# A change to a kernel

A Trainium2 kernel in raw Bass. Each change is traced through the code before it is run; then its result is given, and at the end why.

## The inputs

From the reference program:

~~~python
kernel_name = 'mk_rec_standalone_d1_rec_r8_b88c2e'
~~~

The reference program's inputs, by name, type and shape:

~~~text
r_user: int32 [2048, 1]
r_item: int32 [2048, 3]
r_rec_his: int32 [2048, 200, 3]
L0_rec_table_user: float32 [6250, 64]
L0_rec_table_i1: float32 [1000, 32]
L0_rec_table_i2: float32 [1000, 32]
L0_rec_table_i3: float32 [1000, 32]
L0_rec_w_att1: float32 [36, 384]
L0_rec_b_att1: float32 [36]
L0_rec_w_att2: float32 [1, 36]
L0_rec_b_att2: float32 [1]
L0_rec_w1: float32 [200, 256]
L0_rec_b1: float32 [200]
L0_rec_a1: float32 [200]
L0_rec_g1: float32 [200]
L0_rec_be1: float32 [200]
L0_rec_w2: float32 [80, 200]
L0_rec_b2: float32 [80]
L0_rec_a2: float32 [80]
L0_rec_g2: float32 [80]
L0_rec_be2: float32 [80]
L0_rec_w3: float32 [1, 80]
L0_rec_b3: float32 [1]
~~~

## The kernel

This version passes the check below. Parts that the changes do not touch are left out, as marked.

~~~python
from contextlib import ExitStack
import concourse.bass as bass
from concourse import mybir
F32 = mybir.dt.float32
BF16 = mybir.dt.bfloat16
I32 = mybir.dt.int32
U32 = mybir.dt.uint32
ALU = mybir.AluOpType
ACT = mybir.ActivationFunctionType
AX = mybir.AxisListType
FEAT = (1, 2, 0)
def build(nc, r_user, r_item, r_his, table_user, table_i1, table_i2, table_i3, w_att1, b_att1,
          w_att2, b_att2, w1, b1, a1, g1, be1, w2, b2, a2, g2, be2, w3, b3, out):
    B, HIST, NF = r_his.shape
    V, D = table_i1.shape
    VU, DU = table_user.shape
    HID = w_att1.shape[0]
    H1, H2 = w1.shape[0], w2.shape[0]
    tables = (table_i1, table_i2, table_i3)
    E = NF * D
    EPS = 1e-8
    ROUND = 1.5 * 2.0 ** 23
    POS = HIST // 2
    POSP = 112
    HI, LO = 40, 25
    MID = LO // 2
    FAR = 2.0 ** 100
    HB = 8
    LP = LO + 1
    HJ, U, W = HB + NF * HI, NF * LP, NF * LO
    TILE, HALF = 128, 64
    TILES = B // TILE
    STEPS = 16
    SLOTS = 32
    PER = 16
    RING = 6
    MH = H1 // 2
    ROUNDS = ((0, 4), (4, 8), (8, 12), (12, 16), (16, 19), (19, 22), (22, 25))
    NR = len(ROUNDS)
    assert HI * LO == V and HJ <= 128 and STEPS * 8 == TILE and 2 * POS == HIST
    with ExitStack() as ctx:
        def sb(name, shape, dt=F32):
            return ctx.enter_context(nc.sbuf_tensor(name, shape, dt))
        def pb(name, shape, dt=F32):
            return ctx.enter_context(nc.psum_tensor(name, shape, dt))
        def sem(name):
            return ctx.enter_context(nc.semaphore(name))
        scoretab_flat = sb("scoretab", [128, 2 * NF * HALF * 3 * LO], BF16)
        scoretab = scoretab_flat[:, :].rearrange("p (h j b k v) -> p h j b k v", h=2, j=NF, b=HALF, k=3)
        scores_flat = sb("scores_b", [HJ, TILE * 3 * LO], BF16)
        scores_b = scores_flat[:, :].rearrange("p (b k v) -> p b k v", k=3, v=LO)
        wsum_ring = sb("wsum_ring", [128, 2, W, TILE // 4])
        weightsum = sb("weightsum", [128, 4, LO, TILE // 4])
        onehot_hi = sb("onehot_hi", [POSP, RING, PER, HJ], BF16)
        onehot_lo = sb("onehot_lo", [POS, 2, PER, NF, LP], BF16)
        scaled_lo = sb("scaled_lo", [POS, 2, PER, 3, U], BF16)
        hiT = sb("hiT", [128, 4, PER * POSP + 128 - POSP], BF16)
        score_j = sb("score_j", [POS, 2, PER, NF])
# ... lines 59 to 62 left out
        digits = sb("digits", [POS, 2, 2, 2 * HALF, NF, 2], BF16)
        far_rows = sb("far_rows", [1, 3, LO], BF16)
        far = sb("far", [HB, NF, LO], BF16)
        raw = sb("raw", [2 * HALF, POS * NF], I32)
        raw_f = sb("raw_f", [2 * HALF, POS * NF])
        digit_hi = sb("digit_hi", [2 * HALF, POS * NF], BF16)
        centre = sb("centre", [POS, 1])
        offset = sb("offset", [2 * HALF, 1])
        far_column = sb("far_column", [1, LO])
        digits_b = sb("digits_b", [2 * HALF, 2, POS * NF], BF16)
        iota_i = sb("iota_i", [POS, HI], I32)
# ... lines 74 to 77 left out
        minus_identb = sb("minus_identb", [128, 128], BF16)
        table_blk = sb("table_blk", [HJ, LO, NF, D])
        tableT = sb("tableT", [E + 1, LO, HJ])
        item_ids = sb("item_ids", [TILE, TILES, NF], I32)
        user_ids = sb("user_ids", [TILE, TILES], I32)
# ... lines 83 to 110 left out
        x1_rows = nc.dram_tensor("x1_rows", [MH, 2, B], F32).ap()
# ... lines 112 to 118 left out
        norm1 = tail1[:, 2 * B:4 * B].rearrange("p (m b) -> p m b", m=2)
        tail2 = wsum_ring[0:H2, :, :, :].rearrange("p a u b -> p (a u b)")
        x2, gate2 = tail2[:, 0:B], tail2[:, B:2 * B]
        norm2 = weightsum[0:H2, :, :, :].rearrange("p a l b -> p (a l b)")[:, 0:B]
        sel = pb("sel", [128, 4, 512])
        wsum_ps = pb("wsum_ps", [128, 2, 512])
        acc = pb("acc", [128, 512])
        misc = pb("misc", [128, 512])
# ... lines 127 to 182 left out
        def hi_first(j):
            return HB + j * HI
        def ring_slot(n):
            return n % 5 if n < STEPS - 1 else RING - 1
        def sums_before(k, n):
            return 2 * k - (8 if 5 <= n < STEPS - 1 else 10 if n < 5 else 2 * STEPS - 2)
        def ring_used(k, n):
            return not isinstance(k, int) or sums_before(k, n) > 0
        prologue = (["attw"] + [("tableT", i) for i in range(7)] + [("digit", 1, 0), ("digit", 0, 0), "item", "query",
                                                                    "w1T", "w1uT", "w2T"])
# ... lines 193 to 195 left out
        def bank(seq):
            b = sel[:, seq % 4, :] if isinstance(seq, int) and seq < len(prologue) else misc[:, :]
            return b, b.bitcast(BF16)
        def split_bank(first, r):
            banks = [acc[:, :], misc[:, :], wsum_ps[:, 0, :]] + [sel[:, i, :] for i in range(4)]
            n = ROUNDS[r][1] - ROUNDS[r][0]
            return (banks[r] if first else acc[:, :])[:, 0:n * TILE].rearrange("p (b l) -> p b l", l=n)
        FIN = ["finish", "layer1"]
        PARTS = 7
        FIN_SLOT = 9
        EVERY = {0: "item", 1: "query", 2: ("digit", 1, 1), 3: ("digit", 0, 1), FIN_SLOT + PARTS - 1: "finish",
                 FIN_SLOT + PARTS: "layer1", 19: "userT", 20: ("digit", 1, 0), 21: ("digit", 0, 0)}
        IN_FIRST = {s: w for s, w in EVERY.items() if w not in FIN}
        IN_LAST = {s: w for s, w in EVERY.items() if w not in ("item", "query", ("digit", 1, 0), ("digit", 0, 0))}
        def tasks_of(t):
            if isinstance(t, int) and t == 0:
                return IN_FIRST
            return IN_LAST if isinstance(t, int) and t == TILES - 1 else EVERY
        def tasks_start(t):
            if isinstance(t, int) and t == 0:
                return len(prologue)
            return (t - 1) * len(EVERY) + (len(prologue) + len(IN_FIRST))
        def task_before(t, slot):
            return tasks_start(t) + sorted(tasks_of(t)).index(slot)
        LAST_FIN = tasks_start(TILES - 1) + len(IN_LAST)
        ROWS = (0, 16, 32, 64, 96, 128)
        CHUNKS = len(ROWS) - 1
# ... lines 223 to 226 left out
        SPLIT_DONE = 3 * NR
        LAG = 5
        AHEAD = 2
        N_SMALL = 2 * NF + 1 + 3 + 8
        EARLY = 3
        RUN = 7
# ... lines 233 to 236 left out
        def _(sp):
            def await_ge(signal, value):
                sp.wait_ge(signal, value)
                if not isinstance(value, int):
                    sp.sem_inc(sp_passed, 1)
# ... lines 242 to 252 left out
            for j in range(NF):
                src = tables[FEAT[j]]
                sp.dma_start(table_blk[hi_first(j):hi_first(j) + HI, :, j, :],
                             src.rearrange("(h l) e -> h l e", l=LO)).then_inc(tables_in, 16)
            sp.wait_ge(far_made, 3)
            for j in range(NF):
# ... lines 259 to 261 left out
            def load_rows(h):
                await_ge(digits_b_ready, 2 * h)
                sp.dma_start(raw[:, :], his_rows[bass.ds(h * 2 * HALF, 2 * HALF), :]).then_inc(raw_in, 16)
            def turn_hi(t, n):
                k = t * STEPS + n
                await_ge(hi_ready, k + 1)
                await_ge(lo_rows_ready, k + 1)
                if not (isinstance(k, int) and k < 4):
                    await_ge(sel_full, 2 * k - 6)
                sp.dma_start(hiT[:, n % 4, 0:PER * POSP].rearrange("p (g l) -> p g l", g=PER),
                             onehot_hi[:, ring_slot(n), :, :].rearrange("p g h -> p (g h)"), transpose=True
                             ).then_inc(hiT_in[n % 4], 16)
            def place_scores(t, c):
# ... lines 275 to 278 left out
                else:
                    await_ge(sel_full, SLOTS * t - (SLOTS - b1 // 4))
                hb, rows = b0 // HALF, slice(b0 % HALF, b0 % HALF + b1 - b0)
                for j in range(NF):
                    r = slice(hi_first(j), hi_first(j) + HI)
                    sp.dma_start(scoretab[r, hb, j, rows, :, :].rearrange("p b k v -> p (b k v)"),
                                 scores_b[r, b0:b1, :, :].rearrange("p b k v -> p (b k v)")
                                 ).then_inc(scoretab_in[c], 16)
            def keep_x1(t):
                await_ge(task_copied, task_before(t + 1, FIN_SLOT + PARTS) + 1)
                sp.dma_start(x1_rows[:, :, bass.ds(t * TILE, TILE)], x1_tile[:, :, :]).then_inc(x1_out, 16)
            def tile(t, last=False):
                for n in range(STEPS):
                    if n == 14 and not last:
# ... lines 293 to 315 left out
            with sp.Fori(1, TILES - 1) as t:
                tile(t)
            tile(TILES - 1, last=True)
            sp.wait_ge(head_copied, 8)
            sp.dma_start(out.rearrange("(o b) -> o b", o=1), probs).then_inc(out_done, 16)
            sp.wait_ge(out_done, 16)
        @block.gpsimd
        def _(pool):
            n_step = [0]
            def await_ge(signal, value):
                pool.wait_ge(signal, value)
                if not isinstance(value, int):
                    pool.sem_inc(pool_passed, 1)
            def chain(ins):
                n_step[0] += 1
                ins.then_inc(pool_step, 1)
                pool.wait_ge(pool_step, n_step[0])
            def copy_item_ids(t, made):
                pool.tensor_copy(ids_now[:, 0:NF], ids_u[:, bass.ds(t, 1), 0:NF].rearrange("p o f -> p (o f)")
                                 ).then_inc(ids_ready, 1)
                await_ge(ids_ready, made)
            def gather_items(features):
                for j in features:
                    pool.indirect_dma_start(out=item_rows[:, j, :], out_offset=None, in_=tables[FEAT[j]],
                                            in_offset=bass.IndirectOffsetOnAxis(ap=ids_now[:, j:j + 1], axis=0)
                                            ).then_inc(item_rows_in, 16)
            def gather_users(t, made):
                pool.tensor_copy(ids_now[:, NF:NF + 1], ids_u[:, bass.ds(t, 1), NF:NF + 1].rearrange("p o f -> p (o f)")
                                 ).then_inc(ids_ready, 1)
                await_ge(ids_ready, made)
                pool.indirect_dma_start(out=user_rows[:, :], out_offset=None, in_=table_user,
                                        in_offset=bass.IndirectOffsetOnAxis(ap=ids_now[:, NF:NF + 1], axis=0)
                                        ).then_inc(user_rows_in, 16)
            def split(t, n):
                k = t * STEPS + n
                p2 = n % 2
                def twice(ap):
                    return ap.unsqueeze(2).to_broadcast([POS, PER, 2])
                pool.wait_ge(score_ready, 2 * k + 2)
                third = score_j[:, p2, :, 2]
# ... lines 356 to 363 left out
                pool.wait_ge(parts_step, 3 * k + 2)
                pool.tensor_tensor(score_r[:, :], score[:, :], parts[:, p2, :, 0, 0], ALU.subtract)
                pool.tensor_tensor(parts[:, p2, :, 1, :], twice(score[:, :]), parts[:, p2, :, 0, :], ALU.subtract
                                   ).then_inc(parts_step, 1)
                pool.wait_ge(parts_step, 3 * k + 3)
                pool.tensor_tensor(parts[:, p2, :, 2, :], twice(score_r[:, :]), parts[:, p2, :, 1, :], ALU.subtract
                                   ).then_inc(parts_ready, 1)
            def step(t, n, last=False):
                split(t, n)
                if n == 1 and not last:
                    await_ge(task_full, task_before(t, 0) + 1)
                    copy_item_ids(t + 2, 2 * t + 3)
                    gather_items((0,))
                if n == 2 and not last:
                    gather_items((1, 2))
                if n == 3:
                    if not (isinstance(t, int) and t == 0):
                        await_ge(task_full, tasks_start(t) - 2)
                    gather_users(t, 2 * t + (3 if last else 4))
            chain(pool.memset(identf[:, :], 0.0))
            chain(pool.affine_select(out=identf[:, :], in_=identf[:, :], compare_op=ALU.not_equal, fill=1.0,
                                     base=0, pattern=[[-1, 128]], channel_multiplier=1))
            pool.tensor_copy(identb[:, :], identf[:, :]).then_inc(const_ready, 1)
            pool.tensor_scalar(minus_identb[:, :], identf[:, :], -1.0, None, ALU.mult).then_inc(const_ready, 1)
            chain(pool.iota(iota_i[:, :], pattern=[[1, HI]], base=1, channel_multiplier=0))
            chain(pool.tensor_copy(iota_hi[:, :], iota_i[:, :]))
            chain(pool.iota(iota_i[:, 0:LP], pattern=[[1, LP]], base=-LO, channel_multiplier=0))
            chain(pool.tensor_copy(iota_lo[:, :], iota_i[:, 0:LP]))
            column = far_column[:, :]
            chain(pool.tensor_scalar(column, iota_lo[0:1, 0:LO], float(LO - MID), None, ALU.add))
            chain(pool.tensor_tensor(far_rows[:, 0, :], column, column, ALU.mult))
            pool.tensor_scalar(far_rows[:, 0, :], far_rows[:, 0, :], -FAR, None, ALU.mult).then_inc(far_made, 1)
            pool.tensor_scalar(far_rows[:, 1, :], column, 2.0 * FAR, None, ALU.mult).then_inc(far_made, 1)
            chain(pool.memset(ids_u[:, TILES:TILES + 1, :].bitcast(F32), 0.0))
            pool.sem_inc(const_ready, 1)
            await_ge(item_ids_in, 16)
            for c in range(NF + 1):
                rows = V if c < NF else VU
                src = item_ids[:, :, FEAT[c]] if c < NF else user_ids[:, :]
                if c == NF:
                    copy_item_ids(0, 1)
                    gather_items((0, 1, 2))
                    await_ge(user_ids_in, 16)
                chain(pool.tensor_copy(ids_raw[:, :], src))
                chain(pool.tensor_scalar(ids_neg[:, :], ids_raw[:, :], 0.0, float(rows), ALU.is_lt, ALU.mult))
                chain(pool.tensor_tensor(ids_f[:, :], ids_raw[:, :], ids_neg[:, :], ALU.add))
                chain(pool.tensor_scalar(ids_u[:, 0:TILES, c], ids_f[:, :], 0.0, float(rows - 1), ALU.max, ALU.min))
            await_ge(task_full, ITEM0)
            copy_item_ids(1, 2)
            gather_items((0, 1, 2))
            for n in range(STEPS):
                step(0, n)
            with pool.Fori(1, TILES - 1) as t:
                for n in range(STEPS):
                    step(t, n)
            for n in range(STEPS):
                step(TILES - 1, n, last=True)
        @block.tensor
        def _(pe):
            def await_ge(signal, value):
                pe.wait_ge(signal, value)
                if not isinstance(value, int):
                    pe.sem_inc(pe_passed, 1)
            def hi_columns(s4, g):
                return onehot_hi[0:POS, s4, g, :]
            def read_scores(t, s):
                k = t * SLOTS + s
                if s % 2 == 0:
                    pe.wait_ge(hiT_in[s // 2 % 4], 16 * (t * (STEPS // 4) + s // 8 + 1))
                if 4 * s in ROWS:
                    pe.wait_ge(scoretab_in[ROWS.index(4 * s)], (t + 1) * (NF * 16))
                if not (isinstance(k, int) and k < 2):
                    pe.wait_ge(score_ready, k - 1)
                for c in range(8):
                    b = (s % 16) * 4 + c // 2
                    o = sel[:, 2 * (s % 2) + c // 4, (c % 4) * W:(c % 4 + 1) * W].rearrange("p (j v) -> p j v", j=NF)
                    g = (s % 2) * 8 + c
                    rows = hiT[0:HJ, s // 2 % 4, g * POSP:g * POSP + 128]
                    for i in range(3):
                        mm = pe.matmul(o, rows, scoretab[0:HJ, s // 16, :, b, i, :],
                                       start=(i == 0), stop=(i == 2))
                mm.then_inc(sel_full, 1)
            def add_scores(t, s):
                k = t * SLOTS + s
                n = s // 2
                pe.wait_ge(scaled_ready, t * STEPS + n + 1)
                if not (isinstance(k, int) and k < 2):
                    pe.wait_ge(wsum_copied, k - 1)
                for b in range(4):
                    for i in range(6):
                        g = (s % 2) * 8 + 2 * b + i // 3
                        mm = pe.matmul(wsum_ps[:, s % 2, b * W:(b + 1) * W].rearrange("p (j v) -> p j v", j=NF),
                                       hi_columns(ring_slot(n), g),
                                       scaled_lo[:, n % 2, g, i % 3, :].rearrange("p (j v) -> p j v", j=NF)[:, :, 0:LO],
                                       start=(i == 0), stop=(i == 5))
                mm.then_inc(wsum_full, 1)
            def split_piece(r, piece, copied, first=False):
                o = split_bank(first, r)
                l0, l1 = ROUNDS[r]
                if piece in (1, 2):
                    await_ge(split_copied, copied)
                    mm = pe.matmul(o, minus_identb[:, :], scores_b[:, :, piece - 1, l0:l1], start=False,
                                   stop=(piece == 2), skip_group_check=True)
                else:
                    if piece != "rest" and not (isinstance(copied, int) and copied == 0):
                        await_ge(split_copied, copied)
                    mid = (l0 + l1) // 2
                    for lo in range(mid if piece == "rest" else l0, mid if piece == "first" else l1):
                        mm = pe.matmul(o[:, :, lo - l0], tableT[:, lo, :], queryT[:, :], start=(lo == l0), stop=False,
                                       skip_group_check=True)
                if piece != "first":
                    mm.then_inc(split_full, 1)
            def task(what, seq, t, part=0, parts_n=1):
                def share(items):
                    return items[part * len(items) // parts_n:(part + 1) * len(items) // parts_n]
                misc, misc_b = bank(seq)
                name = what if isinstance(what, str) else what[0]
                if isinstance(seq, int) and seq < len(prologue):
                    copied = {"query": ITEM0}.get(name, 0)
                    if max(copied, seq - 3) > 0:
                        await_ge(task_copied, max(copied, seq - 3))
                elif part == 0:
                    await_ge(task_copied, seq)
                if name == "attw":
                    await_ge(attw_ready, 3)
                    pe.matmul(misc[0:E, 0:1], wa[:, 0, :, :].rearrange("p j e -> p (j e)"), w2col[0:HID, E:E + 1],
                              start=True, stop=True)
                    pe.matmul(misc[0:E, 1:2], wa[:, 3, :, :].rearrange("p j e -> p (j e)"), w2col[0:HID, E:E + 1],
                              start=True, stop=True)
                    mm = pe.matmul(misc[0:E + 1, 2:E + 3], w2col[:, :], wd[:, :], start=True, stop=True)
                elif name == "tableT":
                    await_ge(tables_in, NF * 16)
                    for i in range(min(4, LO - 4 * what[1])):
                        lo = what[1] * 4 + i
                        mm = pe.transpose(misc[0:E, i * HJ:(i + 1) * HJ],
                                          table_blk[:, lo, :, :].rearrange("p j e -> p (j e)"), identf[0:HJ, 0:HJ])
                elif name == "w1T":
                    await_ge(small_in, 16 * N_SMALL)
                    for m in range(2):
                        for g in range(2):
                            i = g * 2 + m
                            mm = pe.transpose(misc[0:E, i * MH:(i + 1) * MH], w1_rows[:, m, g * E:(g + 1) * E],
                                              identf[0:MH, 0:MH])
                elif name == "w1uT":
                    for m in range(2):
                        mm = pe.transpose(misc[0:DU, m * MH:(m + 1) * MH], w1_rows[:, m, 2 * E:2 * E + DU],
                                          identf[0:MH, 0:MH])
                elif name == "w2T":
                    for m in range(2):
                        mm = pe.transpose(misc[0:MH, m * H2:(m + 1) * H2], w2_rows[:, m * MH:(m + 1) * MH],
                                          identf[0:H2, 0:H2])
                elif name == "digit":
                    hb, kind = what[2], what[1]
                    await_ge(digits_b_ready, (t * 2 + hb) * 2 + 2 - kind)
                    src = digits_b[:, kind, :].rearrange("p (l f) -> p f l", f=NF)
                    for j in range(NF):
                        mm = pe.transpose(misc_b[0:POS, 2 * j * HALF:(2 * j + 2) * HALF], src[:, FEAT[j], :], identb[:, :])
                elif name == "item":
                    await_ge(item_rows_in, (t + 1) * (NF * 16))
                    mm = pe.transpose(misc[0:E, 0:TILE], item_rows[:, :, :].rearrange("p j e -> p (j e)"),
                                      identf[:, :])
                elif name == "query":
                    if isinstance(t, int) and t == 0:
                        await_ge(mapq_ready, 1)
                    mm = pe.matmul(misc[0:E + 1, 0:TILE], mapq[:, :], item_now[:, :], start=True, stop=True)
                elif name == "finish":
                    if part == 0:
                        await_ge(weightsum_in, (t + 1) * (4 * NF * 16))
                    for lo in share(range(LO)):
                        mm = pe.matmul(misc[0:E, 0:TILE].rearrange("p (w b) -> p w b", w=4),
                                       table_blk[:, lo, :, :].rearrange("p j e -> p (j e)"),
                                       weightsum[0:HJ, :, lo, :], start=(lo == 0), stop=(lo == LO - 1))
                elif name == "userT":
                    await_ge(user_rows_in, (t + 1) * 16)
                    mm = pe.transpose(misc[0:DU, 0:TILE], user_rows[:, :], identf[:, :])
                elif name == "layer1":
                    items = item_prev[:, :]
                    if isinstance(t, int) and t >= TILES - 2:
                        items = item_last[:, :] if t == TILES - 2 else item_now[0:E, :]
                    for m in range(2):
                        o = misc[0:MH, m * TILE:(m + 1) * TILE]
                        pe.matmul(o, w1T[:, 0, m, :], items, start=True, stop=False)
                        pe.matmul(o, w1T[:, 1, m, :], browseT[:, :], start=False, stop=False)
                        mm = pe.matmul(o, w1T[0:DU, 2, m, :], userT[:, :], start=False, stop=True)
                if part == parts_n - 1:
                    mm.then_inc(task_full, 1)
            def slot(t, s, last=False):
                read_scores(t, s)
                here = tasks_of(t)
                if FIN_SLOT <= s < FIN_SLOT + PARTS:
                    end = FIN_SLOT + PARTS - 1
                    if end in here:
                        task("finish", task_before(t, end), t - 1, s - FIN_SLOT, PARTS)
                elif s in here:
                    what = here[s]
                    of = t
                    if what in ("item", "query", ("digit", 1, 0), ("digit", 0, 0)):
                        of = t + 1
                    elif what == "layer1":
                        of = t - 1
                    task(what, task_before(t, s), of)
                if s >= LAG:
                    add_scores(t, s - LAG)
                elif not (isinstance(t, int) and t == 0):
                    add_scores(t - 1, s - LAG + SLOTS)
                if s in split_at and not last:
                    r, piece = split_at[s]
                    if r == 0 and piece == "first":
                        await_ge(task_copied, task_before(t, 1) + 1)
                    split_piece(r, piece, SPLIT_DONE * (t + 1) + (3 * r + (piece if piece in (1, 2) else 0)))
            pe.wait_ge(const_ready, 1)
            for seq, what in enumerate(prologue):
                task(what, seq, 0)
            for stage in range(3):
                for r in range(NR):
                    if stage == 0 and r == 0:
                        await_ge(task_copied, QUERY0)
                    if stage == 0 and r == 3:
                        await_ge(task_copied, len(prologue))
                    if stage == 1 and r == 0:
                        pe.wait_ge(const_ready, 2)
                    split_piece(r, stage if stage else "all", NR * (stage - 1) + r + 1 if stage else 0, first=True)
            pe.wait_ge(split_copied, 3 * NR)
            for s in range(SLOTS):
                slot(0, s)
            with pe.Fori(0, (TILES - 2) // RUN) as run:
                for i in range(RUN):
                    for s in range(SLOTS):
                        slot(run * RUN + (i + 1), s)
            for s in range(SLOTS):
                slot(TILES - 1, s, last=True)
            for s in range(SLOTS - LAG, SLOTS):
                add_scores(TILES - 1, s)
            for i, what in enumerate(FIN):
                task(what, LAST_FIN + i, TILES - 1)
            for q in range(4):
                pe.wait_ge(y_ready, 2 * q + 2)
                for m in range(2):
                    mm = pe.matmul(sel[0:H2, q, :], w2T[:, m, :], norm1[:, m, q * 512:(q + 1) * 512],
                                   start=(m == 0), stop=(m == 1))
                mm.then_inc(head_full, 1)
            for q in range(4):
                pe.wait_ge(y_ready, 8 + q + 1)
                pe.wait_ge(head_copied, 4)
                pe.matmul(sel[0:1, q, :], w3T[:, :], norm2[:, q * 512:(q + 1) * 512],
                          start=True, stop=True).then_inc(head_full, 1)
        @block.scalar
        def _(act):
            act.dma_start(user_ids[:, :], r_user.rearrange("(t p) o -> p (t o)", p=TILE)).then_inc(user_ids_in, 16)
            n_small = 0
            for g in range(2):
                for j in range(NF):
                    act.dma_start(w1_rows[:, :, g * E + j * D:g * E + (j + 1) * D],
                                  w1.rearrange("(m p) k -> p m k", m=2)[:, :, g * E + FEAT[j] * D:g * E + (FEAT[j] + 1) * D]
                                  ).then_inc(small_in, 16)
                    n_small += 1
            act.dma_start(w1_rows[:, :, 2 * E:2 * E + DU], w1.rearrange("(m p) k -> p m k", m=2)[:, :, 2 * E:2 * E + DU]
                          ).then_inc(small_in, 16)
            act.dma_start(w2_rows, w2).then_inc(small_in, 16)
            act.dma_start(w3T[:, :], w3.rearrange("o h -> h o")).then_inc(small_in, 16)
            act.dma_start(b3s[:, :], b3.rearrange("(o h) -> o h", o=1)).then_inc(small_in, 16)
            n_small += 4
            for i, v in enumerate((b1, a1, g1, be1)):
                act.dma_start(par1[:, i, :], v.rearrange("(m p) -> p m", m=2)).then_inc(small_in, 16)
                n_small += 1
            for i, v in enumerate((b2, a2, g2, be2)):
                act.dma_start(par2[:, i:i + 1], v.rearrange("(p o) -> p o", o=1)).then_inc(small_in, 16)
                n_small += 1
            assert n_small == N_SMALL
            def copy_sums(t, s):
                act.wait_ge(wsum_full, t * SLOTS + s + 1)
                k = t * 4 + s // 8
                if s % 8 == 0 and not (isinstance(k, int) and k < 2):
                    act.wait_ge(weightsum_in, NF * 16 * (k - 1))
                act.activation(wsum_ring[:, (s // 8) % 2, :, 4 * (s % 8):4 * (s % 8) + 4]
                               .rearrange("p u b -> p b u"),
                               wsum_ps[:, s % 2, 0:4 * W].rearrange("p (b u) -> p b u", b=4), ACT.Copy
                               ).then_inc(wsum_copied, 1)
            def split_copy(r, stage, full, first=False):
                act.wait_ge(split_full, full)
                act.activation(scores_b[:, :, stage, slice(*ROUNDS[r])], split_bank(first, r), ACT.Copy
                               ).then_inc(split_copied, 1)
            def task(what, seq, t):
                misc, misc_b = bank(seq)
                act.wait_ge(task_full, seq + 1)
                name = what if isinstance(what, str) else what[0]
                if name == "attw":
                    act.activation(vcol[:, :], misc[0:E, 0:2], ACT.Copy).then_inc(vcol_ready, 1)
                    act.activation(mapq[0:E, E:E + 1], misc[0:E, 0:1], ACT.Copy)
                    ins = act.activation(mapq[E:E + 1, :], misc[E:E + 1, 2:E + 3], ACT.Copy)
                elif name == "tableT":
                    i = what[1]
                    w = min(4, LO - 4 * i)
                    ins = act.activation(tableT[0:E, 4 * i:4 * i + w, :].rearrange("p l h -> p (l h)"),
                                         misc[0:E, 0:w * HJ], ACT.Copy)
                elif name == "w1T":
                    ins = act.activation(w1T[:, 0:2, :, :].rearrange("p g m h -> p (g m h)"), misc[0:E, 0:4 * MH], ACT.Copy)
                elif name == "w1uT":
                    ins = act.activation(w1T[0:DU, 2, :, :].rearrange("p m h -> p (m h)"), misc[0:DU, 0:2 * MH], ACT.Copy)
                elif name == "w2T":
                    ins = act.activation(w2T[:, :, :].rearrange("p m h -> p (m h)"), misc[0:MH, 0:2 * H2], ACT.Copy)
                elif name == "digit":
                    kind, hb = what[1], what[2]
                    if not (isinstance(t, int) and t == 0):
                        if kind == 1:
                            act.wait_ge(hi_ready, (t - 1) * STEPS + 8 * hb + 8)
                        else:
                            act.wait_ge(lo_ready, (t - 1) * STEPS + 8 * hb + 8)
                    src = misc_b[0:POS, 0:2 * NF * HALF]
                    ins = act.activation(digits[:, hb, kind, :, :, :].rearrange("p g j d -> p j g d"),
                                         src.rearrange("p (j g) -> p j g", j=NF).unsqueeze(3)
                                         .to_broadcast([POS, NF, 2 * HALF, 2]), ACT.Copy)
                elif name == "item":
                    if not (isinstance(t, int) and t <= 1):
                        act.activation(item_prev[:, :], item_last[:, :], ACT.Copy).then_inc(item_kept, 1)
                        act.wait_ge(item_kept, 2 * t - 2)
                    if not (isinstance(t, int) and t == 0):
                        act.activation(item_last[:, :], item_now[0:E, :], ACT.Copy).then_inc(item_kept, 1)
                        act.wait_ge(item_kept, 2 * t - 1)
                    ins = act.activation(item_now[0:E, :], misc[0:E, 0:TILE], ACT.Copy)
                elif name == "query":
                    ins = act.activation(queryT[:, :], misc[0:E + 1, 0:TILE], ACT.Copy)
                elif name == "finish":
                    ins = act.activation(browseT[:, :], misc[0:E, 0:TILE], ACT.Copy)
                elif name == "userT":
                    ins = act.activation(userT[:, :], misc[0:DU, 0:TILE], ACT.Copy)
                elif name == "layer1":
                    direct = isinstance(t, int) and t >= TILES - 2
                    if direct:
                        act.wait_ge(scoretab_in[CHUNKS - 1], TILES * NF * 16)
                    for m in range(2):
                        o = x1[:, m, t * TILE:(t + 1) * TILE] if direct else x1_tile[:, m, :]
                        ins = act.activation(o, misc[0:MH, m * TILE:(m + 1) * TILE], ACT.Identity, bias=par1[:, 0, m:m + 1])
                ins.then_inc(task_copied, 1)
            def collect_sums(t, w, j):
                k = 4 * t + w
                if j == 0:
                    act.wait_ge(wsum_copied, 8 * k + 8)
                    if not (isinstance(k, int) and k < 1):
                        act.wait_ge(weightsum_in, NF * 16 * k)
                    if w == 0 and not (isinstance(t, int) and t == 0):
                        act.wait_ge(task_full, task_before(t, FIN_SLOT + PARTS - 1) + 1)
                r = slice(hi_first(j) if j else 0, hi_first(j) + HI)
                act.dma_start(weightsum[r, w, :, :].rearrange("p l b -> p (l b)"),
                              wsum_ring[r, w % 2, j * LO:(j + 1) * LO, :].rearrange("p l b -> p (l b)")
                              ).then_inc(weightsum_in, 16)
            def scale_raw(h):
                act.wait_ge(raw_in, 16 * (h + 1))
                act.activation(raw_f[:, :], raw[:, :], ACT.Identity, bias=offset[:, :], scale=1.0 / LO
                               ).then_inc(raw_f_ready, 1)
            def lo_rows(t, n):
# ... lines 715 to 723 left out
                if ring_used(k, n):
                    act.wait_ge(wsum_full, sums_before(k, n))
                low = digits[:, hb, 0, g0:g0 + PER, :, 0]
                rows = onehot_hi[0:POS, ring_slot(n), :, 1:1 + 2 * NF].rearrange("p g (j i) -> p g j i", i=2)
                act.activation(rows[:, :, :, 0], low, ACT.Identity, bias=centre[:, :])
                act.activation(rows[:, :, :, 1], low, ACT.Square, bias=centre[:, :]).then_inc(lo_rows_ready, 1)
            def slot(t, s, last=False):
                here = tasks_of(t)
                if s in here:
                    what = here[s]
                    of = t
                    if what in ("item", "query", ("digit", 1, 0), ("digit", 0, 0)):
                        of = t + 1
                    elif what in FIN:
                        of = t - 1
                    task(what, task_before(t, s), of)
                if s >= LAG:
                    copy_sums(t, s - LAG)
                elif not (isinstance(t, int) and t == 0):
                    copy_sums(t - 1, s - LAG + SLOTS)
                ahead = s // 2 + AHEAD
                if s % 2 == 0 and ahead < STEPS:
                    lo_rows(t, ahead)
                elif s % 2 == 0 and not last:
                    lo_rows(t + 1, ahead - STEPS)
                if s in (4, 5, 6) and not (isinstance(t, int) and t == 0):
                    collect_sums(t - 1, 3, s - 4)
                for w, first in enumerate((16, 20, 28)):
                    if first <= s < first + NF:
                        collect_sums(t, w, s - first)
                if s in (8, 23) and not last:
                    scale_raw(2 * t + 2 + s // 23)
                if s == SLOTS - 2 and not last and not (isinstance(t, int) and t == 0):
                    act.wait_ge(x1_out, 16 * t)
                if s in split_at and split_at[s][1] != "first" and not last:
                    r, piece = split_at[s]
                    stage = piece if piece in (1, 2) else 0
                    if r == 0 and stage == 0:
                        for c in range(CHUNKS):
                            act.wait_ge(scoretab_in[c], (t + 1) * (NF * 16))
                    split_copy(r, stage, SPLIT_DONE * (t + 1) + (3 * r + stage + 1))
# ... lines 765 to 775 left out
            for stage in range(3):
                for r in range(NR):
                    split_copy(r, stage, NR * stage + r + 1, first=True)
            for s in range(SLOTS):
                slot(0, s)
# ... lines 781 to 783 left out
            for s in range(SLOTS):
                slot(TILES - 1, s, last=True)
            for s in range(SLOTS - LAG, SLOTS):
                copy_sums(TILES - 1, s)
# ... lines 788 to 801 left out
            for q in range(4):
                act.wait_ge(head_full, q + 1)
                act.activation(x2[:, q * 512:(q + 1) * 512], sel[0:H2, q, :], ACT.Identity,
                               bias=par2[:, 0:1]).then_inc(head_copied, 1)
            act.wait_ge(dve_tail, 3)
# ... lines 807 to 813 left out
            for q in range(4):
                act.wait_ge(head_full, 4 + q + 1)
                act.activation(probs[:, q * 512:(q + 1) * 512], sel[0:1, q, :], ACT.Sigmoid,
                               bias=b3s[:, :]).then_inc(head_copied, 1)
        @block.vector
        def _(dve):
            def onehot_high(t, n):
# ... lines 821 to 826 left out
                if ring_used(k, n):
                    dve.wait_ge(wsum_full, sums_before(k, n))
                dve.tensor_tensor(onehot_hi[0:POS, ring_slot(n), :, HB:].rearrange("p g (j v d) -> p g j v d", j=NF, d=2),
                                  digits[:, hb, 1, g0:g0 + PER, :, :].unsqueeze(3)
                                  .to_broadcast([POS, PER, NF, HI // 2, 2]),
                                  iota_hi[:, :].rearrange("p (v d) -> p v d", d=2).unsqueeze(1).unsqueeze(1)
                                  .to_broadcast([POS, PER, NF, HI // 2, 2]),
                                  ALU.is_equal).then_inc(hi_ready, 1)
            def onehot_low(t, n):
# ... lines 836 to 843 left out
                dve.tensor_tensor(onehot_lo[:, n % 2, :, :, :].rearrange("p q j (v d) -> p (q j) v d", d=2),
                                  digits[:, hb, 0, g0:g0 + PER, :, :].rearrange("p g j d -> p (g j) d").unsqueeze(2)
                                  .to_broadcast([POS, PER * NF, LP // 2, 2]),
                                  iota_lo[:, :].rearrange("p (v d) -> p v d", d=2).unsqueeze(1)
                                  .to_broadcast([POS, PER * NF, LP // 2, 2]),
                                  ALU.is_equal).then_inc(lo_ready, 1)
            def pick(t, s):
                k = t * SLOTS + s
                n = s // 2
                g0 = (s % 2) * 8
                dve.wait_ge(sel_full, k + 1)
                dve.tensor_reduce(score_j[:, n % 2, g0:g0 + 8, :].rearrange("p (q c) j -> p q (c j)", q=2),
                                  sel[0:POS, 2 * (s % 2):2 * (s % 2) + 2, 0:4 * W].rearrange("p q (c v) -> p q c v", v=LO),
                                  AX.X, ALU.max).then_inc(score_ready, 1)
            def scale(t, n):
# ... lines 859 to 863 left out
                ins = dve.tensor_tensor(
                    scaled_lo[:, n % 2, :, :, :].rearrange("p q i (u d) -> p (q i) u d", d=2),
                    onehot_lo[:, n % 2, :, :, :].rearrange("p q j v -> p q (j v)").unsqueeze(2)
                    .to_broadcast([POS, PER, 3, U]).rearrange("p q i (u d) -> p q i u d", d=2),
                    parts[:, n % 2, :, :, :].rearrange("p q i d -> p (q i) d").unsqueeze(2)
                    .to_broadcast([POS, 3 * PER, U // 2, 2]), ALU.mult)
                ins.then_inc(scaled_ready, 1)
            def make_digits(h, op, taken):
# ... lines 872 to 875 left out
                elif op == 1:
                    if not (isinstance(taken, int) and taken == 0):
                        dve.wait_ge(task_full, taken)
                    dve.wait_ge(digit_hi_ready, h + 1)
                    first = raw[:, :].rearrange("p (l f) -> p l f", f=NF)[:, :, 0:1].to_broadcast([2 * HALF, POS, NF])
                    dve.scalar_tensor_tensor(digits_b[:, 1, :].rearrange("p (l f) -> p l f", f=NF), first, 1.0,
                                             digit_hi[:, :].rearrange("p (l f) -> p l f", f=NF), ALU.min, ALU.mult
                                             ).then_inc(digits_b_ready, 1)
                else:
                    dve.scalar_tensor_tensor(digits_b[:, 0, :], digit_hi[:, :], -float(LO), raw[:, :], ALU.mult, ALU.add
                                             ).then_inc(digits_b_ready, 1)
            def step(t, n, last=False):
                pick(t, 2 * n)
                if n + AHEAD < STEPS:
# ... lines 890 to 900 left out
                elif not (isinstance(t, int) and t == 0):
                    scale(t - 1, STEPS - 1)
            dve.memset(centre[:, :], float(LO - MID)).then_inc(bias_ready, 1)
            dve.memset(offset[:, :], -float(MID) / LO).then_inc(bias_ready, 1)
            dve.memset(w2col[:, :], 0.0).then_inc(dve_tail_pre, 1)
            dve.memset(wd[:, :], 0.0).then_inc(dve_tail_pre, 1)
# ... lines 907 to 914 left out
            dve.wait_ge(dve_tail_pre, 3)
            dve.memset(tableT[E:E + 1, :, hi_first(NF - 1):HJ], 1.0).then_inc(blk_zero, 1)
            dve.wait_ge(weights_in, (NF + 3) * 16)
            flat = [wa[:, a, :, :].rearrange("p j e -> p (j e)") for a in range(4)]
# ... lines 919 to 935 left out
            for hb in range(2):
                for j in range(NF):
                    ins = dve.tensor_copy(scoretab[0:HB, hb, j, :, 0, :],
                                          far[:, j, :].unsqueeze(1).to_broadcast([HB, HALF, LO]))
                ins.then_inc(scoretab_zero, 1)
            dve.wait_ge(const_ready, 3)
# ... lines 942 to 950 left out
            for n in range(STEPS):
                step(TILES - 1, n, last=True)
            scale(TILES - 1, STEPS - 1)
            dve.wait_ge(x1_in, 16)
# ... lines 955 to 958 left out
            def chain(ins):
                tail_n[0] += 1
                ins.then_inc(dve_tail_pre, 1)
                dve.wait_ge(dve_tail_pre, tail_n[0])
            def moments(x, rows, m0, m1, q0):
                for m in range(m0, m1):
                    for q in range(q0, 4):
                        ins = dve.bn_stats(stats[0:rows, m, q, :], x(m)[:, q * 512:(q + 1) * 512])
                chain(ins)
                for m in range(m0, m1):
                    ins = dve.bn_aggr(mv[0:rows, m, :], stats[0:rows, m, :, :].rearrange("p q s -> p (q s)"))
                chain(ins)
                dve.tensor_scalar(dice[0:rows, m0:m1, 0], mv[0:rows, m0:m1, 1], float(B) / (B - 1), EPS,
                                  ALU.mult, ALU.add).then_inc(dve_tail, 1)
            def affine(rows, m0, m1, gamma, beta, alpha):
                d = dice[0:rows, m0:m1, :]
                dve.tensor_scalar(d[:, :, 5], alpha, -1.0, 1.0, ALU.mult, ALU.add)
                chain(dve.reciprocal(d[:, :, 2], d[:, :, 1]))
                chain(dve.tensor_tensor(d[:, :, 3], d[:, :, 2], gamma, ALU.mult))
                chain(dve.tensor_tensor(d[:, :, 6], mv[0:rows, m0:m1, 0], d[:, :, 3], ALU.mult))
                dve.tensor_tensor(d[:, :, 4], beta, d[:, :, 6], ALU.subtract).then_inc(dve_tail, 1)
            dve.wait_ge(task_copied, LAST_FIN + len(FIN))
# ... lines 981 to 999 left out
_INS = ['r_user', 'r_item', 'r_rec_his', 'L0_rec_table_user', 'L0_rec_table_i1', 'L0_rec_table_i2',
# ... lines 1001 to 1003 left out
def kernel(**inputs):
    import numpy as np
    import concourse.bacc as bacc
    from concourse.bass_utils import run_bass_kernel_spmd
    nc = bacc.Bacc("TRN2", target_bir_lowering=False, num_devices=1)
    arrays, args = {}, []
    for name in _INS:
        a = np.ascontiguousarray(inputs[name])
        arrays[f"in_{name}_dram"] = a
        args.append(nc.dram_tensor(f"in_{name}_dram", a.shape, mybir.dt.from_np(a.dtype), kind="ExternalInput").ap())
    rows = inputs["r_user"].shape[0]
    out = nc.dram_tensor("out_0_dram", (rows,), F32, kind="ExternalOutput").ap()
    build(nc, *args, out)
    r = run_bass_kernel_spmd(nc, [arrays], core_ids=[0])
    return r.results[0]["out_0_dram"]
~~~

## The check

Each version is built for the chip and then run in the instruction-level simulator with its race detector on. The run must end, and the outputs must be finite and agree with the reference within bounds. A version can fail by a data race, a semaphore race, a deadlock, NaN or inf, wrong values, a read of memory that it has not written, or a refusal by the build. The simulator fills memory that was never written with NaN and refuses most reads of bytes that still belong to an earlier tile.

## Change 1, to the kernel above

~~~diff
--- before.py
+++ after.py
@@ -426,6 +426,14 @@
                     pe.sem_inc(pe_passed, 1)
             def hi_columns(s4, g):
                 return onehot_hi[0:POS, s4, g, :]
+            def sum_parts(o, rows, parts3, clears):
+                def out(n):
+                    return o.rearrange("p (j v) -> p j v", j=NF).unsqueeze(1).to_broadcast([128, n, NF, LO])
+                first = 0
+                if clears:
+                    pe.matmul(out(1), rows, parts3[:, 0:1], start=True, stop=False, skip_group_check=True)
+                    first = 1
+                return pe.matmul(out(3 - first), rows, parts3[:, first:3], start=False, stop=True, skip_group_check=True)
             def read_scores(t, s):
                 k = t * SLOTS + s
                 if s % 2 == 0:
@@ -436,12 +444,10 @@
                     pe.wait_ge(score_ready, k - 1)
                 for c in range(8):
                     b = (s % 16) * 4 + c // 2
-                    o = sel[:, 2 * (s % 2) + c // 4, (c % 4) * W:(c % 4 + 1) * W].rearrange("p (j v) -> p j v", j=NF)
                     g = (s % 2) * 8 + c
                     rows = hiT[0:HJ, s // 2 % 4, g * POSP:g * POSP + 128]
-                    for i in range(3):
-                        mm = pe.matmul(o, rows, scoretab[0:HJ, s // 16, :, b, i, :],
-                                       start=(i == 0), stop=(i == 2))
+                    o = sel[:, 2 * (s % 2) + c // 4, (c % 4) * W:(c % 4 + 1) * W]
+                    mm = sum_parts(o, rows, scoretab[0:HJ, s // 16, :, b, :, :].rearrange("p j k v -> p k j v"), c % 4 == 0)
                 mm.then_inc(sel_full, 1)
             def add_scores(t, s):
                 k = t * SLOTS + s
@@ -450,12 +456,11 @@
                 if not (isinstance(k, int) and k < 2):
                     pe.wait_ge(wsum_copied, k - 1)
                 for b in range(4):
-                    for i in range(6):
-                        g = (s % 2) * 8 + 2 * b + i // 3
-                        mm = pe.matmul(wsum_ps[:, s % 2, b * W:(b + 1) * W].rearrange("p (j v) -> p j v", j=NF),
-                                       hi_columns(ring_slot(n), g),
-                                       scaled_lo[:, n % 2, g, i % 3, :].rearrange("p (j v) -> p j v", j=NF)[:, :, 0:LO],
-                                       start=(i == 0), stop=(i == 5))
+                    for half in range(2):
+                        g = (s % 2) * 8 + 2 * b + half
+                        low = scaled_lo[:, n % 2, g, :, :].rearrange("p k (j v) -> p k j v", j=NF)[:, :, :, 0:LO]
+                        mm = sum_parts(wsum_ps[:, s % 2, b * W:(b + 1) * W], hi_columns(ring_slot(n), g), low,
+                                       b == 0 and half == 0)
                 mm.then_inc(wsum_full, 1)
             def split_piece(r, piece, copied, first=False):
                 o = split_bank(first, r)
~~~

### Trace

1. Diff by hunk.
 - Hunk 1 adds `sum_parts(o, rows, parts3, clears)` to the tensor engine's block. It makes an output view with a broadcast dim of `n`. It issues an optional `start=True` matmul on part 0, then one `start=False` matmul over the remaining two parts, or over all three.
 - Hunk 2 (`read_scores`) replaces three matmuls per `c` with one `sum_parts`, with `clears` set to `c % 4 == 0`. It touches the `sel` banks, `hiT`, `scoretab` and the `sel_full` increment.
 - Hunk 3 (`add_scores`) replaces six matmuls per `b` with two `sum_parts` calls (`half`), with `clears` only at `b == 0 and half == 0`. It touches `wsum_ps`, `onehot_hi`, `scaled_lo` and the `wsum_full` increment.

2. Shapes in `read_scores`. HB=8, NF=3 (three entries of `FEAT`) and HI=40, so HJ=128; LO=25 and W=75. `scoretab[0:HJ, s // 16, :, b, :, :]` keeps (j, k, v) = (3, 3, 25), and the rearrange gives (k, j, v). `parts3[:, 0:1]` is [128, 1, 3, 25], 75 columns; `first:3` is 150 or 225 columns. `out(n)` is [128, n, 3, 25], the same shape. `rows` is `g * POSP:g * POSP + 128`, so M=128, matching the 128 in `to_broadcast`. The Trainium skill gives a moving maximum of 512 columns, and 225 is under it. The output addresses only columns (c%4)*75 to (c%4)*75+74, at most 299, inside one 512-column bank. The sizes are legal.

3. Shapes in `add_scores`. `scaled_lo` is [POS, 2, PER, 3, U] with U=NF*LP=78. `scaled_lo[:, n % 2, g, :, :]` is [POS, 3, 78], split to (k, 3, 26) and cut to `0:LO`, which gives [POS, 3, 3, 25]. The old operand was `scaled_lo[:, n % 2, g, i % 3, :]` with the same split and cut, so k replaces i%3. `hi_columns` is [POS, HJ], so M=128 and K=POS on both operands. This matches too.

4. Is the accumulation complete without `start` in groups c=1, 2, 3? For s=0, c=0: `clears` is true, so a `start=True` matmul on bank 0 clears the bits of the whole bank over all four quadrants and writes part 0 to columns 0..74. Parts 1 and 2 then add there. For c=1, columns 75..149 have clear bits, so the first value to reach each column overwrites and sets its bit. c=2 and c=3 behave alike on 150..224 and 225..299. At c=4 `c // 4` is 1 and `c % 4 == 0` again, so bank 1 is cleared. For s=1 the banks are 2 and 3, treated the same. At s=2 bank 0 returns and is cleared at c=0 before use. The zero region is the 2 KiB bank by written quadrants, so columns 75..299 are covered by the clear although the clearing matmul writes only 0..74.

5. Does a later `start=True` destroy an open sum? Within one bank the only clear is the first instruction of the sequence, and the groups after it use disjoint columns of the same 128 partitions. That is the idiom of one `first_mm` per bank with disjoint columns. `split_piece` also already starts only at `lo == l0` and lets later `lo` columns find clear bits. No sum is cut off.

6. Does one matmul that names each output column three times sum the three? The view from `to_broadcast([128, n, NF, LO])` has step 0 over n. For c=1 the stream is 75 columns of part 0, 75 of part 1, 75 of part 2, all onto columns 75..149. The rule for a write without `first_mm` is per element: overwrite and set where the bit is clear, add where it is set. If applied column by column in stream order, part 0 overwrites, then parts 1 and 2 add. The clearing call streams only part 0, so the `start=True` form never meets a repeated column; had it streamed all three, each could have overwritten the previous. A treatment of the instruction as one block write would instead leave only the last part, a gross error. The Trainium skill does not say what happens for repeated columns inside one matmul output; it states that columns stream one per cycle and that a near-memory add acts per element. Its warning on repeated destinations concerns DMA, whose read-modify-write is unlocked across descriptors, a different mechanism. The printed lines favour the sum; this stays the residual risk.

7. `wsum_ps`, s=0 to 5 and on. Bank s%2. At b=0, half=0: clear and part 0, then parts 1 and 2. At b=0, half=1: g is one higher, `start=False` with n=3, bits set, so three more adds, as old i=3..5. At b=1, half=0: columns 75..149 are clear after the b=0 clear, so part 0 overwrites; half=1 adds. The last, b=3, uses 225..299. The six contributions per b are the old ones in the old order, so rounding order is also unchanged. Stale bits from `split_bank(first)` in `wsum_ps[:, 0, :]`, or from the prologue's use of `sel`, are removed by the first clear.

8. Ordering against readers. The waits `score_ready, k - 1` and `wsum_copied, k - 1` stand before the loops unchanged. At k=2, bank 0 of `sel` is cleared only after `score_ready` reaches 1, which is `pick` of s=0 done. At k=2 in `add_scores`, `wsum_copied` must reach 1, the copy of s=0. A clear changes only bits, and its data writes wait as before. No new bank conflict arises.

9. Semaphore counts. `sum_parts` returns its last matmul, and `mm` after the loop is the c=7 or b=3, half=1 one. `mm.then_inc(sel_full, 1)` and `mm.then_inc(wsum_full, 1)` still fire once per slot, and matmuls finish in program order, so the increment covers the earlier ones. The counts seen by `pick`, `turn_hi`, `copy_sums` and `sums_before` are unchanged. No deadlock enters.

10. Builder matters. The inner function `out` shadows the DRAM `out` only inside `sum_parts`; the sync engine's final store still uses the outer one. Groups without a start carry `skip_group_check=True`, as `split_piece` does. Data types remain bf16 by bf16 into fp32. Output dims beyond the partition are three, with a zero step in the first; dim 0 still steps one partition. The Trainium skill does not state a ban on a zero step in a matmul output.

11. Reads of unwritten data. `scoretab` k=0..2 and `scaled_lo` k=0..2 with v 0..24 were all read before, under the same `scoretab_in` and `scaled_ready` waits. Each new read spans the same bytes. The writers in `scale` and `place_scores` are partly left out, but neither is touched.

12. Weighing. Waits, counts, shapes and bank clears hold. The riskiest access is the zero-step output `out(3 - first)`; what closes it is the per-element written-bit rule together with `parts3[:, 0:1]` being alone under `start=True`. If that rule were applied per instruction, wrong values would be met first; a refusal of the zero step comes next. The forecast is a pass, with that doubt kept.

Verdict before the run: it passes the check (chance of passing: 69 in 100).

### Result

The version was refused by the build.

~~~text
AssertionError: Matmult output 0 (sel): the access pattern [[2048, 128], [0, 2], [1, 75]] ([step, count] pairs, steps in elements) names some elements more than once. No semaphore wait can go between two writes of one instruction, and bass does not define which of them stays (an accumulating DMA loses additions). Name each element once, or split the instruction into several, each waiting for the one before to complete.
  line 593, in _: slot(0, s)
  line 556, in slot: read_scores(t, s)
  line 450, in read_scores: mm = sum_parts(o, rows, scoretab[0:HJ, s // 16, :, b, :, :].rearrange("p j k v -> p k j v"), c % 4 == 0)
  line 436, in sum_parts: return pe.matmul(out(3 - first), rows, parts3[:, first:3], start=False, stop=True, skip_group_check=True)
~~~

## Why change 1 failed

Another version passed the same check. Against the failing version (the hunks that bear on the fault; one other is left out):

~~~diff
--- before.py
+++ after.py
@@ -426,14 +426,6 @@
                     pe.sem_inc(pe_passed, 1)
             def hi_columns(s4, g):
                 return onehot_hi[0:POS, s4, g, :]
-            def sum_parts(o, rows, parts3, clears):
-                def out(n):
-                    return o.rearrange("p (j v) -> p j v", j=NF).unsqueeze(1).to_broadcast([128, n, NF, LO])
-                first = 0
-                if clears:
-                    pe.matmul(out(1), rows, parts3[:, 0:1], start=True, stop=False, skip_group_check=True)
-                    first = 1
-                return pe.matmul(out(3 - first), rows, parts3[:, first:3], start=False, stop=True, skip_group_check=True)
             def read_scores(t, s):
                 k = t * SLOTS + s
                 if s % 2 == 0:
@@ -444,10 +436,12 @@
                     pe.wait_ge(score_ready, k - 1)
                 for c in range(8):
                     b = (s % 16) * 4 + c // 2
+                    o = sel[:, 2 * (s % 2) + c // 4, (c % 4) * W:(c % 4 + 1) * W].rearrange("p (j v) -> p j v", j=NF)
                     g = (s % 2) * 8 + c
                     rows = hiT[0:HJ, s // 2 % 4, g * POSP:g * POSP + 128]
-                    o = sel[:, 2 * (s % 2) + c // 4, (c % 4) * W:(c % 4 + 1) * W]
-                    mm = sum_parts(o, rows, scoretab[0:HJ, s // 16, :, b, :, :].rearrange("p j k v -> p k j v"), c % 4 == 0)
+                    for i in range(3):
+                        mm = pe.matmul(o, rows, scoretab[0:HJ, s // 16, :, b, i, :],
+                                       start=(i == 0), stop=(i == 2))
                 mm.then_inc(sel_full, 1)
             def add_scores(t, s):
                 k = t * SLOTS + s
@@ -456,11 +450,12 @@
                 if not (isinstance(k, int) and k < 2):
                     pe.wait_ge(wsum_copied, k - 1)
                 for b in range(4):
-                    for half in range(2):
-                        g = (s % 2) * 8 + 2 * b + half
-                        low = scaled_lo[:, n % 2, g, :, :].rearrange("p k (j v) -> p k j v", j=NF)[:, :, :, 0:LO]
-                        mm = sum_parts(wsum_ps[:, s % 2, b * W:(b + 1) * W], hi_columns(ring_slot(n), g), low,
-                                       b == 0 and half == 0)
+                    for i in range(6):
+                        g = (s % 2) * 8 + 2 * b + i // 3
+                        mm = pe.matmul(wsum_ps[:, s % 2, b * W:(b + 1) * W].rearrange("p (j v) -> p j v", j=NF),
+                                       hi_columns(ring_slot(n), g),
+                                       scaled_lo[:, n % 2, g, i % 3, :].rearrange("p (j v) -> p j v", j=NF)[:, :, 0:LO],
+                                       start=(i == 0), stop=(i == 5))
                 mm.then_inc(wsum_full, 1)
             def split_piece(r, piece, copied, first=False):
                 o = split_bank(first, r)
~~~

`out(n)` in `sum_parts` uses `.unsqueeze(1).to_broadcast([128, n, NF, LO])` as a matmul output, so with n above 1 a zero-step dimension names each output element n times.

The first case is met at `slot(0, s)` with s = 0, in `read_scores`, c = 0. `clears` is true, so `out(1)` names each element once and is accepted. Then `first` is 1 and `out(3 - first)` is `out(2)`. The message prints it as `[[2048, 128], [0, 2], [1, 75]]`: 4 * 512 = 2048 elements per `sel` partition row, two repeats at step 0, and NF * LO = 75 adjacent columns. The builder's assertion refuses it.

The deciding rule comes from the message: an output pattern must name each element once.

Removing `sum_parts` and restoring the two loops cures this. `read_scores` again issues three matmuls per `c`, and `add_scores` six per `b`, each naming its 75 columns once, with the sum carried between instructions by `start=(i == 0)`. The `add_scores` calls, with two or three repeats, hold the same pattern but were not reached. There `first` may be 0, giving `[0, 3]`.

On a chip. The build refuses this version, so no program exists and nothing reaches a chip.

The trace in hindsight. Step 10 went wrong. It wrote "The Trainium skill does not state a ban on a zero step in a matmul output" and closed on that sentence. Step 6 had the deciding pattern exactly, "names each output column three times", but asked only whether the sums would come out. It assumed per-element accumulation inside one instruction, and set aside the DMA page's objection that no semaphore wait can go between two writes of one DMA as a different mechanism; the message gives that same reason for the matmul.

The printed code offered a clue: every earlier `to_broadcast` is on a source operand, never on an output.

Step 12 ranked wrong values before a refusal, though a build check comes before any value. Step 10's three output dimensions are two in the message, because j and v merge into 75. The zero-region reasoning in steps 4, 5 and 7 agrees with the PSUM page. The trace's named doubt, the zero step, is absent from the passing version.

To carry over. When a change folds several accumulating matmuls into one by broadcasting the output view, write out the output's step and count pairs: this builder refuses a zero step with a count above 1, whatever the written bits would have done.
